# A change to a kernel

A Trainium2 kernel in Tile for eight cores. Each change is traced through the code before it is run; then its result is given, and at the end why.

## The reference

~~~python
import numpy as np
import jax
import jax.numpy as jnp
def _softmax(x, axis=-1):
    return jax.nn.softmax(x, axis=axis)
def _gelu(x):
    return jax.nn.gelu(x, approximate=True)
def _silu(x):
    return jax.nn.silu(x)
def _sigmoid(x):
    return jax.nn.sigmoid(x)
def _layernorm(x, axis=-1, eps=1e-05):
    m = jnp.mean(x, axis=axis, keepdims=True)
    v = jnp.var(x, axis=axis, keepdims=True)
    return (x - m) / jnp.sqrt(v + eps)
def _scatter_add(tgt, idx, src, axis=0):
    return tgt.at[idx].add(src)
def _segment_sum(src, seg, n):
    return jax.ops.segment_sum(src, seg, n)
kernel_name = 'mk_cond_seq_d1_seqx_r2_bbc130'
def setup_float32(seed: int=0):
    np.random.seed(seed)
    _w = jnp.asarray
    def _rec_inputs():
        import jax
        import jax.numpy as jnp
        _rk = jax.random.key(0)
        x = -0.0002928 + 1 * jax.random.normal(jax.random.fold_in(_rk, 1), (2, 2048, 512), jnp.float32)
        _lenS = 2048 - jax.random.randint(jax.random.fold_in(_rk, 7), (2,), 0, max(1, 2048 // 4) + 1, jnp.int32)
        _lenS2 = 2048 - jax.random.randint(jax.random.fold_in(_rk, 8), (2,), 0, max(1, 2048 // 4) + 1, jnp.int32)
        cond_1024 = 0.000887014 + 1.03683 * jax.random.normal(jax.random.fold_in(_rk, 11), (2, 512), jnp.float32)
        return (x, cond_1024)
    x, cond_1024 = _rec_inputs()
    def _L0_cond_setup():
        import jax, jax.numpy as jnp
        import numpy as np
        D = 512
        H = 16
        DH = D // H
        FF = int(D * 2.0)
        EPS = 1e-06
        def _ln(t):
            mu = jnp.mean(t, axis=-1, keepdims=True)
            var = jnp.mean((t - mu) ** 2, axis=-1, keepdims=True)
            return (t - mu) * jax.lax.rsqrt(var + EPS)
        key = jax.random.key(0)
        ks = jax.random.split(key, 16)
        B, L = (2, 1024)
        s = 0.02
        return {'x': jax.random.normal(ks[0], (B, L, D), jnp.float32), 'c': jax.random.normal(ks[1], (B, 1, D), jnp.float32), 'Wq': jax.random.normal(ks[2], (D, D), jnp.float32) * s, 'bq': jnp.zeros((D,), jnp.float32), 'Wk': jax.random.normal(ks[3], (D, D), jnp.float32) * s, 'bk': jnp.zeros((D,), jnp.float32), 'Wv': jax.random.normal(ks[4], (D, D), jnp.float32) * s, 'bv': jnp.zeros((D,), jnp.float32), 'Wo': jax.random.normal(ks[5], (D, D), jnp.float32) * s, 'bo': jnp.zeros((D,), jnp.float32), 'W1': jax.random.normal(ks[6], (D, FF), jnp.float32) * s, 'b1': jnp.zeros((FF,), jnp.float32), 'W2': jax.random.normal(ks[7], (FF, D), jnp.float32) * s, 'b2': jnp.zeros((D,), jnp.float32), 'Wada': jax.random.normal(ks[8], (D, 6 * D), jnp.float32) * s, 'bada': jnp.zeros((6 * D,), jnp.float32)}
    _L0_cond_all = _L0_cond_setup()
    _L0_cond_in = {k: v for k, v in _L0_cond_all.items() if k in ('Wq', 'bq', 'Wk', 'bk', 'Wv', 'bv', 'Wo', 'bo', 'W1', 'b1', 'W2', 'b2', 'Wada', 'bada')}
    del _L0_cond_all
    return {'x': x, 'cond_1024': cond_1024, 'L0_cond_Wq': _L0_cond_in['Wq'], 'L0_cond_bq': _L0_cond_in['bq'], 'L0_cond_Wk': _L0_cond_in['Wk'], 'L0_cond_bk': _L0_cond_in['bk'], 'L0_cond_Wv': _L0_cond_in['Wv'], 'L0_cond_bv': _L0_cond_in['bv'], 'L0_cond_Wo': _L0_cond_in['Wo'], 'L0_cond_bo': _L0_cond_in['bo'], 'L0_cond_W1': _L0_cond_in['W1'], 'L0_cond_b1': _L0_cond_in['b1'], 'L0_cond_W2': _L0_cond_in['W2'], 'L0_cond_b2': _L0_cond_in['b2'], 'L0_cond_Wada': _L0_cond_in['Wada'], 'L0_cond_bada': _L0_cond_in['bada']}
def reference_float32(x, cond_1024, L0_cond_Wq, L0_cond_bq, L0_cond_Wk, L0_cond_bk, L0_cond_Wv, L0_cond_bv, L0_cond_Wo, L0_cond_bo, L0_cond_W1, L0_cond_b1, L0_cond_W2, L0_cond_b2, L0_cond_Wada, L0_cond_bada):
    import jax
    import jax.numpy as jnp
    def _L0_cond_ref(x, c, Wq, bq, Wk, bk, Wv, bv, Wo, bo, W1, b1, W2, b2, Wada, bada):
        import jax, jax.numpy as jnp
        import numpy as np
        D = 512
        H = 16
        DH = D // H
        FF = int(D * 2.0)
        EPS = 1e-06
        def _ln(t):
            mu = jnp.mean(t, axis=-1, keepdims=True)
            var = jnp.mean((t - mu) ** 2, axis=-1, keepdims=True)
            return (t - mu) * jax.lax.rsqrt(var + EPS)
        B, L, _ = x.shape
        ada = jax.nn.silu(c) @ Wada + bada
        shift_msa, scale_msa, gate_msa, shift_mlp, scale_mlp, gate_mlp = jnp.split(ada, 6, axis=-1)
        h = _ln(x) * (1.0 + scale_msa) + shift_msa
        q = (h @ Wq + bq).reshape(B, L, H, DH)
        k = (h @ Wk + bk).reshape(B, L, H, DH)
        v = (h @ Wv + bv).reshape(B, L, H, DH)
        scale = 1.0 / np.sqrt(DH).astype(np.float32)
        scores = jnp.einsum('blhe,bshe->bhls', q, k)
        A = jax.nn.softmax(scale * scores, axis=-1)
        out = jnp.einsum('bhls,bshd->blhd', A, v)
        out = jnp.transpose(out, (0, 2, 1, 3)).reshape(B, L, H * DH)
        x = x + gate_msa * (out @ Wo + bo)
        h2 = _ln(x) * (1.0 + scale_mlp) + shift_mlp
        m = jax.nn.gelu(h2 @ W1 + b1, approximate=False) @ W2 + b2
        return x + gate_mlp * m
    x = _L0_cond_ref(x, cond_1024[:, None, :], L0_cond_Wq, L0_cond_bq, L0_cond_Wk, L0_cond_bk, L0_cond_Wv, L0_cond_bv, L0_cond_Wo, L0_cond_bo, L0_cond_W1, L0_cond_b1, L0_cond_W2, L0_cond_b2, L0_cond_Wada, L0_cond_bada)
    return x
_drawn_inputs = setup_float32
def setup_float32(seed=0):
    import zlib
    import numpy as np
    out = dict(_drawn_inputs(seed))
    spreads = {'L0_cond_bq': (0.0, 0.8),
     'L0_cond_bk': (0.0, 0.8),
     'L0_cond_bv': (0.0, 0.666),
     'L0_cond_bo': (0.0, 0.272),
     'L0_cond_b1': (0.0, 0.72),
     'L0_cond_b2': (0.0, 0.296),
     'L0_cond_bada': (0.0, 0.318)}
    factors = {'L0_cond_Wq': 8.0, 'L0_cond_Wk': 8.0, 'L0_cond_Wv': 3.212}
    for name, (base, spread) in spreads.items():
        noise = np.random.default_rng([zlib.crc32(name.encode()), seed]).standard_normal(out[name].shape)
        drawn = base * np.exp(spread * noise) if base else spread * noise
        out[name] = jnp.asarray(drawn.astype(out[name].dtype))
    for name, factor in factors.items():
        out[name] = (out[name] * factor).astype(out[name].dtype)
    return out
def setup_inputs():
    return {k: jnp.asarray(v).astype(jnp.bfloat16) for k, v in setup_float32(0).items()}
def reference(**inputs):
    out = reference_float32(**{k: v.astype(jnp.float32) for k, v in inputs.items()})
    return jax.tree.map(lambda v: v.astype(jnp.bfloat16), out)
~~~

## The kernel

This version passes the check below.

~~~python
from concourse import mybir
import concourse.bass as bass
from concourse.masks import make_identity
BF = mybir.dt.bfloat16
F32 = mybir.dt.float32
AF = mybir.ActivationFunctionType
OP = mybir.AluOpType
PE = mybir.EngineType.PE
ACT = mybir.EngineType.Activation
GROUPS = [list(range(8))]
D, L, FF = 512, 2048, 1024
EPS = 1e-6
SCALE = 32 ** -0.5
SHIFT = 70.0
SUM_MIN, SUM_MAX = 1e-28, 1e33
def input_shard_spec():
    hp = ("core_b", "hbm")
    return {
        "x": ("core_a", None, None),
        "L0_cond_Wada": (None, ("core_a", "core_b", "hbm")),
        "L0_cond_bada": (("core_a", "core_b", "hbm"),),
        "L0_cond_Wq": (None, hp),
        "L0_cond_Wk": (None, hp),
        "L0_cond_Wv": (None, hp),
        "L0_cond_bq": (hp,),
        "L0_cond_bk": (hp,),
        "L0_cond_bv": (hp,),
    }
def kernel(tc, ins, outs):
    nc = tc.nc
    x, cond = ins["x"], ins["cond_1024"]
    W = {k: ins["L0_cond_" + k] for k in
         ("Wq", "bq", "Wk", "bk", "Wv", "bv", "Wo", "bo", "W1", "b1", "W2", "b2", "Wada", "bada")}
    out = outs[0]
    pid = nc.partition_id()
    with tc.sbuf_pool(name="const", bufs=1) as cp, tc.sbuf_pool(name="work", bufs=2) as wp, \
            tc.psum_pool(name="ps", bufs=1) as ps, tc.manual_schedule():
        nc.scalar.preload_act_table_set("natural_log_exp_and_others")
        ident = cp.tile([128, 128], BF, name="ident")
        make_identity(nc, ident[:])
        bsel = nc.vector.partition_id() // 4
        xg = [cp.tile([128, 2, 2, 512], BF, name=f"xg{g}") for g in range(4)]
        rowa = cp.tile([16, 128], BF, name="rowa")
        rowb = cp.tile([16, 128], BF, name="rowb")
        wada = cp.tile([128, 4, 384], BF, name="wada")
        wqkv = cp.tile([128, 3, 4, 128], BF, name="wqkv")
        wo = cp.tile([128, 4, 512], BF, name="wo")
        w1 = cp.tile([128, 4, 1024], BF, name="w1")
        w2 = cp.tile([128, 8, 512], BF, name="w2")
        bvb = cp.tile([128, 128], BF, name="bvb")
        brow = cp.tile([128, 2, 512], BF, name="brow")
        xown = cp.tile([128, 4, 512], BF, name="xown")
        xv = x[0].rearrange("(i b m a t) d -> a b i t m d", b=2, m=2, a=2, t=2)
        def ldx(g, t, eng):
            eng.dma_start(out=xg[g][:, t], in_=xv[g // 2, g % 2, :, t])
        def row(v):
            return v.rearrange("(k p) -> k p", p=128)
        nc.scalar.dma_start(out=rowa[0:8, :], in_=cond.rearrange("b (k p) -> (b k) p", p=128))
        nc.scalar.dma_start(out=rowa[8:11, :], in_=row(W["bada"][:]))
        nc.sync.dma_start(out=wada[:], in_=W["Wada"][:, :].rearrange("(k p) d -> p k d", p=128))
        ldx(0, 0, nc.sync)
        ldx(0, 1, nc.sync)
        def ldw(i):
            return nc.sync.dma_start(out=wqkv[:, i], in_=W[("Wq", "Wk", "Wv")[i]][:, :].rearrange("(k p) d -> p k d", p=128))
        ldw(1)
        ldw(0)
        nc.scalar.dma_start(out=rowb[0:1, :], in_=row(W["bq"][:]))
        nc.scalar.dma_start(out=rowb[1:2, :], in_=row(W["bk"][:]))
        nc.scalar.dma_start(out=rowb[2:10, :], in_=row(W["b1"][:]))
        def late_loads():
            first = ldw(2)
            nc.sync.dma_start(out=bvb[:], in_=W["bv"][:].rearrange("(o d) -> o d", o=1).broadcast_to([128, 128]))
            for g in (1, 2, 3):
                for t in range(2):
                    ldx(g, t, nc.sync)
            nc.sync.dma_start(out=wo[:], in_=W["Wo"][:, :].rearrange("(k p) d -> p k d", p=128))
            nc.sync.dma_start(out=w1[:], in_=W["W1"][:, :].rearrange("(k p) d -> p k d", p=128))
            nc.sync.dma_start(out=w2[:], in_=W["W2"][:, :].rearrange("(k p) d -> p k d", p=128))
            for i, src in enumerate((W["bo"][:], W["b2"][:])):
                nc.sync.dma_start(out=brow[:, i, :], in_=src.rearrange("(o d) -> o d", o=1).broadcast_to([128, 512]))
            nc.sync.dma_start(
                out=xown[:],
                in_=x[0].rearrange("(j h p) d -> p h j d", j=4, p=128)[:, :, bass.ds(pid % 4, 1), :].rearrange("p h j d -> p h (j d)"))
            return first
        zeros = cp.tile([128, 512], BF, name="zeros")
        nc.vector.memset(zeros[:], 0.0)
        ones = cp.tile([128, 128], BF, name="ones")
        nc.vector.memset(ones[:], 1.0)
        mhalf = cp.tile([128, 4], F32, name="mhalf")
        nc.gpsimd.memset(mhalf[:], -0.5)
        QT = cp.tile([128, 4, 512], BF, name="QT")
        KT = cp.tile([128, 2048], BF, name="KT")
        VO = cp.tile([128, 16, 4, 64], BF, name="VO")
        nc.gpsimd.memset(VO[:].rearrange("p t h e -> p (t h) e")[:, :, 32:64], 1.0)
        Q2 = [cp.tile([128, 2, 512], BF, name=f"Q2_{h}") for h in range(2)]
        K2 = [cp.tile([128, 2048], BF, name=f"K2_{h}") for h in range(2)]
        nc.vector.memset(Q2[0][:], 0.0)
        nc.vector.memset(K2[0][:], 0.0)
        tail = []
        def mtile(name, shape=(128, 512), dt=F32):
            tag = "m"
            if tail:
                tail[0] += 1
                tag = "mS"[tail[0] % 2]
            return ps.tile(list(shape), dt, name=name, tag=tag, bufs=2)
        ada = cp.tile([128, 24], F32, name="ada")
        cols = cp.tile([128, 10], F32, name="cols")
        sc = cp.tile([128, 4, 2], BF, name="sc")
        ca = cp.tile([128, 11], F32, name="ca")
        every = cp.tile([128, 8, 6], F32, name="every")
        def cond1(during):
            pt = mtile("pt", dt=BF)
            nc.tensor.transpose(pt[:, 0:11], rowa[0:11, :], ident[0:11, 0:11])
            nc.vector.tensor_copy(out=ca[:], in_=pt[:, 0:11])
            sg = cp.tile([128, 8], F32, name="sg")
            nc.scalar.activation(out=sg[:], in_=ca[:, 0:8], func=AF.Exp, scale=-1.0)
            during()
            nc.vector.tensor_scalar_add(sg[:], sg[:], 1.0)
            nc.vector.reciprocal(out=sg[:], in_=sg[:])
            nc.vector.tensor_tensor(out=sc[:].rearrange("p k b -> p b k"), in0=sg[:].rearrange("p (b k) -> p b k", b=2),
                                    in1=ca[:, 0:8].rearrange("p (b k) -> p b k", b=2), op=OP.mult)
        def cond2():
            p = mtile("pa", (128, 3, 2))
            for m in range(3):
                for k in range(4):
                    nc.tensor.matmul(p[:, m, :], lhsT=wada[:, k, 128 * m:128 * m + 128], rhs=sc[:, k, :], start=(k == 0), stop=(k == 3))
            mine = cp.tile([128, 2, 3], F32, name="mine")
            made = nc.vector.tensor_tensor(out=mine[:].rearrange("p b m -> p m b"), in0=p[:],
                                           in1=ca[:, 8:11].unsqueeze(2).broadcast_to([128, 3, 2]), op=OP.add)
            with tc.collective(replica_groups=GROUPS, shared_outs=[every[:]], sems=1) as cc:
                (recv,) = cc.sems
                inc = cc.remote_dma_broadcast_einops(every[:], mine[:].rearrange("p b m -> p (b m)"), remote_sem=recv, repeat="R p f -> S p R f")
                cc.wait_inc(recv, inc, acquire=[every[:]])
            clear1()
            first = late_loads()
            tc.add_manual_dep(first.ins, made.ins.name, mybir.DependencyInfo(mybir.DependencyClass.Sync, mybir.DependencyReason.DATA),
                              reason="the bulk loads stay behind the small exchange")
        def cond3():
            pt = mtile("pt2", dt=BF)
            nc.tensor.transpose(pt[:, 0:10], rowb[0:10, :], ident[0:10, 0:10])
            nc.vector.tensor_copy(out=cols[:], in_=pt[:, 0:10])
            nc.vector.tensor_copy(out=ada[:].rearrange("p (r m) -> p r m", r=8), in_=every[:, :, bass.ds(bsel * 3, 3)])
        wqs = cp.tile([128, 3, 4, 128], BF, name="wqs")
        qkb = cp.tile([128, 2], F32, name="qkb")
        vb = cp.tile([128, 128], F32, name="vb")
        sh = cp.tile([128, 4], BF, name="sh")
        s1 = cp.tile([128, 4], F32, name="s1")
        def qkv_weights():
            nc.vector.tensor_scalar_add(s1[:], ada[:, 4:8], 1.0)
            nc.vector.tensor_copy(out=sh[:], in_=ada[:, 0:4])
            for k in range(4):
                nc.vector.tensor_scalar(out=wqs[:, 0:2, k, :], in0=wqkv[:, 0:2, k, :], scalar1=s1[:, k:k + 1], scalar2=None, op0=OP.mult)
            p = mtile("pb")
            for i in range(2):
                for k in range(4):
                    nc.tensor.matmul(p[:, i:i + 1], lhsT=wqkv[:, i, k, :], rhs=sh[:, k:k + 1], start=(k == 0), stop=(k == 3))
            nc.vector.tensor_tensor(out=qkb[:], in0=p[:, 0:2], in1=cols[:, 0:2], op=OP.add)
        def v_weights():
            for k in range(4):
                nc.vector.tensor_scalar(out=wqs[:, 2, k, :], in0=wqkv[:, 2, k, :], scalar1=s1[:, k:k + 1], scalar2=None, op0=OP.mult)
            shb = cp.tile([128, 4, 128], BF, name="shb")
            nc.vector.tensor_copy(out=shb[:], in_=sh[:].unsqueeze(2).broadcast_to([128, 4, 128]))
            p = mtile("pb2")
            for k in range(4):
                nc.tensor.matmul(p[:, 0:128], lhsT=shb[:, k, :], rhs=wqkv[:, 2, k, :], start=(k == 0), stop=(k == 3))
            nc.vector.tensor_tensor(out=vb[:], in0=p[:, 0:128], in1=bvb[:], op=OP.add)
        def rstd_act(mv, rs):
            n = rs.shape[1]
            lv = wp.tile([128, 4], F32, name="lv")
            nc.scalar.activation(out=lv[:, 0:n], in_=mv[:, :, 1], func=AF.Ln, bias=EPS)
            nc.scalar.activation(out=rs, in_=lv[:, 0:n], func=AF.Exp, scale=-0.5)
        def rstd_pool(mv, rs, R=slice(0, 128)):
            n = rs.shape[1]
            ve = wp.tile([128, 4], F32, name="ve")
            nc.vector.tensor_scalar_add(ve[R, 0:n], mv[:, :, 1], EPS)
            nc.gpsimd.tensor_tensor(out=rs, in0=ve[R, 0:n], in1=mhalf[R, 0:n], op=OP.pow)
        def neg_mean(mv, rs, nm):
            nc.vector.scalar_tensor_tensor(out=nm, in0=mv[:, :, 0], scalar=-1.0, in1=rs, op0=OP.mult, op1=OP.mult)
        xns, hTs, stat = {}, {}, {}
        def ln1_bn(g, hf, t):
            xf = xg[g][:].rearrange("p a b d -> p (a b) d")
            if t == 0:
                stat[g, hf] = [wp.tile([128, 2, 6], F32, name="st"), wp.tile([128, 2, 2], F32, name="mv"), wp.tile([128, 2], F32, name="rs")]
            nc.vector.bn_stats(out=stat[g, hf][0][:, t, :], in_=xf[:, 2 * hf + t, :])
        def ln1_rs(g, hf):
            st, mv, rs = stat[g, hf]
            for t in range(2):
                nc.vector.bn_aggr(out=mv[:, t, :], in_=st[:, t, :])
            (rstd_act if g < 2 else rstd_pool)(mv, rs[:])
        def ln1_stats(g, hf):
            for t in range(2):
                ln1_bn(g, hf, t)
            ln1_rs(g, hf)
        def ln1_xn(g, hf):
            if g not in xns:
                xns[g] = wp.tile([128, 4, 512], BF, name="xn")
            xn = xns[g]
            xf = xg[g][:].rearrange("p a b d -> p (a b) d")
            _, mv, rs = stat.pop((g, hf))
            nm = wp.tile([128, 2], F32, name="nm")
            neg_mean(mv, rs[:], nm[:])
            for t in range(2):
                o, x_ = xn[:, 2 * hf + t, :], xf[:, 2 * hf + t, :]
                if g == 0 and hf == 1:
                    nc.scalar.activation(out=o, in_=x_, func=AF.Identity, scale=rs[:, t:t + 1], bias=nm[:, t:t + 1])
                else:
                    eng = nc.gpsimd if (g > 0 and t == 1) else nc.vector
                    eng.tensor_scalar(out=o, in0=x_, scalar1=rs[:, t:t + 1], scalar2=nm[:, t:t + 1], op0=OP.mult, op1=OP.add)
        def tr1(g, t):
            if t == 0:
                hTs[g] = wp.tile([128, 4, 512], BF, name="hT", bufs=2)
            hT, xn = hTs[g], xns[g]
            p = ps.tile([128, 4, 128], BF, name="ptr0", tag="S", bufs=2) if g == 0 else mtile("ptr", (128, 4, 128), BF)
            for k in range(4):
                nc.tensor.transpose(p[:, k, :], xn[:, t, 128 * k:128 * k + 128], ident[:])
            if g < 3 or t % 2 == 1:
                nc.scalar.copy(out=hT[:, :, 128 * t:128 * t + 128], in_=p[:])
            else:
                nc.vector.tensor_copy(out=hT[:, :, 128 * t:128 * t + 128], in_=p[:])
        def proj(g):
            hT = hTs[g]
            a, b = g // 2, g % 2
            def nxt(t):
                if 0 < g < 3:
                    tr1(g + 1, t)
            p = mtile("pk")
            for k in range(4):
                nc.tensor.matmul(p[:], lhsT=wqs[:, 1, k, :], rhs=hT[:, k, :], start=(k == 0), stop=(k == 3))
            kc = slice(512 * g, 512 * g + 512)
            if g < 3:
                nc.scalar.activation(out=KT[:, kc], in_=p[:], func=AF.Identity, bias=qkb[:, 1:2])
            else:
                nc.vector.tensor_scalar(out=KT[:, kc], in0=p[:], scalar1=qkb[:, 1:2], scalar2=None, op0=OP.add)
            for j in range(2):
                nc.gpsimd.tensor_copy(out=K2[0][64 * j:64 * j + 32, kc], in_=KT[0:32, kc])
            if g == 1:
                ln1_stats(3, 0)
            yield 2048
            nxt(0)
            p = mtile("pq", (128, 2, 256))
            for k in range(4):
                nc.tensor.matmul(p[:], lhsT=wqs[:, 0, k, :], rhs=hT[:, k, :], start=(k == 0), stop=(k == 3))
            qc = slice(256 * b, 256 * b + 256)
            if g < 3:
                nc.scalar.activation(out=QT[:, 2 * a:2 * a + 2, qc], in_=p[:], func=AF.Identity, bias=qkb[:, 0:1])
            else:
                nc.vector.tensor_scalar(out=QT[:, 2 * a:2 * a + 2, qc], in0=p[:], scalar1=qkb[:, 0:1], scalar2=None, op0=OP.add)
            for j in range(2):
                nc.gpsimd.tensor_copy(out=Q2[0][64 * j:64 * j + 32, a, qc], in_=QT[0:32, 2 * a + j, qc])
            if g == 1:
                ln1_stats(3, 1)
            yield 2048
            nxt(1)
            p = mtile("pv", (128, 4, 128))
            for t in range(4):
                for k in range(4):
                    nc.tensor.matmul(p[:, t, :], lhsT=hT[:, k, 128 * t:128 * t + 128], rhs=wqs[:, 2, k, :], start=(k == 0), stop=(k == 3))
                if t == 1:
                    nxt(2)
                    yield 1024
            if g == 0:
                ln1_stats(1, 0)
                ln1_stats(1, 1)
            nc.vector.tensor_tensor(out=VO[:, 4 * g:4 * g + 4, :, 0:32], in0=p[:].rearrange("p t (h e) -> p t h e", h=4),
                                    in1=vb[:].rearrange("p (h e) -> p h e", h=4).unsqueeze(1).broadcast_to([128, 4, 4, 32]), op=OP.add)
            nxt(3)
            if g == 1:
                ln1_xn(3, 0)
                ln1_xn(3, 1)
            ready.append(g)
            if g == 3:
                replicate(1)
            yield 2048
        def clear1():
            nc.gpsimd.memset(Q2[1][:], 0.0)
            nc.gpsimd.memset(K2[1][:], 0.0)
        def replicate(h):
            for j in range(2):
                for a in range(2):
                    nc.sync.dma_start(out=Q2[h % 2][64 * j:64 * j + 32, a, :], in_=QT[32 * h:32 * h + 32, 2 * a + j, :])
                nc.sync.dma_start(out=K2[h % 2][64 * j:64 * j + 32, :], in_=KT[32 * h:32 * h + 32, :])
        b1c = cp.tile([128, 8], F32, name="b1c")
        b2r = cp.tile([128, 512], F32, name="b2r")
        xres = cp.tile([128, 4, 512], F32, name="xres")
        gm = cp.tile([128, 2, 512], BF, name="gm")
        def late():
            s2 = cp.tile([128, 4], F32, name="s2")
            sh2 = cp.tile([128, 4], BF, name="sh2")
            nc.vector.tensor_scalar_add(s2[:], ada[:, 16:20], 1.0)
            nc.vector.tensor_copy(out=sh2[:], in_=ada[:, 12:16])
            dgs = []
            for n, c0 in enumerate((8, 20)):
                dg = wp.tile([128, 4, 128], BF, name="dg", bufs=2)
                for m in range(4):
                    nc.vector.tensor_scalar(out=dg[:, m, :], in0=ident[:], scalar1=ada[:, c0 + m:c0 + m + 1], scalar2=None, op0=OP.mult)
                dgs.append(dg)
            yield "d", 2
            yield "lock"
            for n, dg in enumerate(dgs):
                p = mtile("pg")
                nc.tensor.matmul(p[:], lhsT=ones[:], rhs=dg[:].rearrange("p a b -> p (a b)"), start=True, stop=True)
                nc.vector.tensor_copy(out=gm[:, n, :], in_=p[:])
                yield 512
            for k in range(4):
                nc.vector.tensor_tensor(out=wo[:, k, :], in0=wo[:, k, :], in1=gm[:, 0, :], op=OP.mult)
            bor = cp.tile([128, 512], F32, name="bor")
            nc.gpsimd.tensor_tensor(out=bor[:], in0=brow[:, 0, :], in1=gm[:, 0, :], op=OP.mult)
            for c in range(4):
                nc.gpsimd.tensor_tensor(out=xres[:, c, :], in0=xown[:, c, :], in1=bor[:], op=OP.add)
            nc.gpsimd.tensor_tensor(out=b2r[:], in0=brow[:, 1, :], in1=gm[:, 1, :], op=OP.mult)
            for k in range(8):
                nc.gpsimd.tensor_tensor(out=w2[:, k, :], in0=w2[:, k, :], in1=gm[:, 1, :], op=OP.mult)
            p = mtile("pb1")
            for m in range(8):
                for k in range(4):
                    nc.tensor.matmul(p[:, m:m + 1], lhsT=w1[:, k, 128 * m:128 * m + 128], rhs=sh2[:, k:k + 1], start=(k == 0), stop=(k == 3))
                if m % 2:
                    yield 512
            nc.vector.tensor_tensor(out=b1c[:], in0=p[:, 0:8], in1=cols[:, 2:10], op=OP.add)
            for k in range(4):
                nc.vector.tensor_scalar(out=w1[:, k, :], in0=w1[:, k, :], scalar1=s2[:, k:k + 1], scalar2=None, op0=OP.mult)
            yield "unlock", 2
        def q_cols(h, part, j, c0, c1):
            q = Q2[h % 2][64 * j:64 * j + 64]
            if h < 3:
                return q[:, part, c0:c1]
            return q.rearrange("p a (m i) -> p a m i", m=4)[:, :, :, 64 * part:64 * part + 64]
        def s_unit(h, part, segs):
            s = ps.tile([128, 2, 512], F32, name="S", bufs=2)
            for kt, c0, c1, off in segs:
                for j in range(2):
                    for c in range(2):
                        o = s[64 * c:64 * c + 64, j, off:off + c1 - c0]
                        if h == 3:
                            o = o.rearrange("p (a m i) -> p a m i", a=2, m=4)
                        nc.tensor.matmul(o, lhsT=K2[h % 2][64 * j:64 * j + 64, 128 * kt + 64 * c:128 * kt + 64 * c + 64],
                                         rhs=q_cols(h, part, j, c0, c1), start=True, stop=True, skip_group_check=True)
            p = wp.tile([128, 2, 512], BF, name="P", bufs=8)
            nc.scalar.activation(out=p[:], in_=s[:], func=AF.Exp, scale=SCALE, bias=-SHIFT)
            return p
        acc = {}
        def av_unit(h, part, segs, p):
            if (h, part) not in acc:
                acc[h, part] = ps.tile([128, 2, 512], F32, name="acc")
                if (h, part) == (0, 0):
                    for r in range(2):
                        nc.tensor.matmul(acc[h, part][:, r, :], lhsT=zeros[:, 0:128], rhs=zeros[:], start=True, stop=False, skip_group_check=True)
            o = acc[h, part]
            for kt, c0, c1, off in segs:
                for r in range(2):
                    for j in range(2):
                        nc.tensor.matmul(o[64 * j:64 * j + 64, r, c0:c1], lhsT=VO[64 * r:64 * r + 64, kt, h, :],
                                         rhs=p[64 * r:64 * r + 64, j, off:off + c1 - c0],
                                         start=(kt == 0 and (h, part) != (0, 0)), stop=False, skip_group_check=True)
        heads = {}
        lo = cp.tile([128, 16], F32, name="lo")
        hi = cp.tile([128, 16], F32, name="hi")
        nc.gpsimd.memset(lo[:], 1.0)
        nc.gpsimd.memset(hi[:], 1.0)
        pick = cp.tile([128, 128], BF, name="pick")
        nc.gpsimd.memset(pick[:], 0.0)
        for j in range(2):
            nc.gpsimd.memset(pick[64 * j + 32:64 * j + 64, :], 1.0)
        def bad_rows(o, R):
            bad = cp.tile([128, 2, 16], BF, name="bad")
            nc.vector.tensor_scalar(out=bad[:, 0, :], in0=lo[:], scalar1=SUM_MIN, scalar2=None, op0=OP.is_lt)
            nc.vector.tensor_scalar(out=bad[:, 1, :], in0=hi[:], scalar1=SUM_MAX, scalar2=None, op0=OP.is_gt)
            p = mtile("pbad")
            nc.tensor.matmul(p[:, 0:32], lhsT=pick[:], rhs=bad[:].rearrange("p a b -> p (a b)"), start=True, stop=True)
            nc.vector.tensor_reduce(out=o, in_=p[R, 0:32], op=OP.max, axis=mybir.AxisListType.X)
        def normalize(h, part):
            o = acc.pop((h, part))
            if h not in heads:
                heads[h] = wp.tile([128, 4, 128], BF, name="A")
            A = heads[h]
            t0 = wp.tile([128, 512], F32, name="t0", bufs=1)
            t1 = wp.tile([128, 512], F32, name="t1", bufs=1)
            if (h, part) == (3, 1):
                nc.scalar.copy(out=t0[:], in_=o[:, 0, :])
            else:
                nc.vector.tensor_copy(out=t0[:], in_=o[:, 0, :])
            nc.vector.tensor_tensor(out=t1[:], in0=o[:, 1, :], in1=t0[:], op=OP.add)
            zt = wp.tile([128, 16, 32], F32, name="zt", bufs=1)
            nc.vector.transpose(zt[:].rearrange("p a b -> p (a b)"), t1[:])
            rc = wp.tile([128, 16], F32, name="rc", bufs=1)
            nc.vector.reciprocal(out=rc[:], in_=zt[:, :, 0])
            rz = wp.tile([128, 512], F32, name="rz", bufs=1)
            nc.vector.transpose(rz[:].rearrange("p (a b) -> p a b", b=32), rc[:].unsqueeze(2).broadcast_to([128, 16, 32]))
            for j in range(2):
                ov, zv = t1[64 * j:64 * j + 32, :], rz[64 * j + 32:64 * j + 64, :]
                if h < 3:
                    q = 64 * part + 32 * j
                    nc.vector.tensor_tensor(out=A[q:q + 32].rearrange("p a b -> p (a b)"), in0=ov, in1=zv, op=OP.mult)
                else:
                    for a in range(2):
                        q = 64 * a + 32 * j
                        nc.vector.tensor_tensor(out=A[q:q + 32, :, 64 * part:64 * part + 64],
                                                in0=ov.rearrange("p (a m i) -> p a m i", a=2, m=4)[:, a],
                                                in1=zv.rearrange("p (a m i) -> p a m i", a=2, m=4)[:, a], op=OP.mult)
            nc.vector.tensor_tensor(out=lo[:], in0=lo[:], in1=zt[:, :, 0], op=OP.min)
            nc.vector.tensor_tensor(out=hi[:], in0=hi[:], in1=zt[:, :, 0], op=OP.max)
        us, xbs, ges = {}, {}, {}
        class Prod:
            def __init__(self, name):
                self.p = [mtile(f"{name}{r}") for r in range(1 if tail else 2)]
            def mm(self, rows, cols, lhsT, rhs, start, stop):
                if len(self.p) == 1:
                    nc.tensor.matmul(self.p[0][rows, cols], lhsT=lhsT, rhs=rhs, start=start, stop=stop)
                    return
                for r in range(2):
                    for c in range(rows.start, rows.stop, 64):
                        nc.tensor.matmul(self.p[r][c:c + 64, cols], lhsT=lhsT[64 * r:64 * r + 64, c - rows.start:c - rows.start + 64],
                                         rhs=rhs[64 * r:64 * r + 64], start=start, stop=stop, skip_group_check=True)
            def add(self, out, view, other):
                if len(self.p) == 2:
                    t = wp.tile([128, 512], F32, name="two")
                    nc.vector.tensor_tensor(out=view(t), in0=view(self.p[0]), in1=other, op=OP.add)
                    other = view(t)
                nc.vector.tensor_tensor(out=out, in0=view(self.p[-1]), in1=other, op=OP.add)
        def norm2(x1, R):
            st = wp.tile([128, 2, 6], F32, name="st")
            mv = wp.tile([128, 2, 2], F32, name="mv")
            rs = wp.tile([128, 2], F32, name="rs")
            nm = wp.tile([128, 2], F32, name="nm")
            nc.vector.bn_stats(out=st[R, 0, :], in_=x1[R, :])
            nc.vector.bn_aggr(out=mv[R, 0, :], in_=st[R, 0, :])
            rstd_pool(mv[R, 0:1, :], rs[R, 0:1], R)
            neg_mean(mv[R, 0:1, :], rs[R, 0:1], nm[R, 0:1])
            xn = wp.tile([128, 512], BF, name="xn2")
            nc.vector.tensor_scalar(out=xn[R, :], in0=x1[R, :], scalar1=rs[R, 0:1], scalar2=nm[R, 0:1], op0=OP.mult, op1=OP.add)
            xb = wp.tile([128, 512], F32, name="xb", bufs=4)
            nc.gpsimd.tensor_tensor(out=xb[R, :], in0=x1[R, :], in1=b2r[R, :], op=OP.add)
            return xn, xb
        def turn2(xn, R):
            n = R.stop - R.start
            q = mtile("ptr2", (128, 4, 128), BF)
            for k in range(4):
                nc.tensor.transpose(q[:, k, 0:n], xn[R, 128 * k:128 * k + 128], ident[R, R])
            h2 = wp.tile([128, 4, 128], BF, name="h2")
            nc.vector.tensor_copy(out=h2[:, :, 0:n], in_=q[:, :, 0:n])
            return h2
        def post_a(blk):
            h, r0, n = blk
            R = slice(r0, r0 + n)
            A = heads[h]
            yield "lock"
            p = Prod("po")
            for k in range(4):
                p.mm(R, slice(0, 512), A[:, k, R], wo[:, k, :], k == 0, k == 3)
                yield 4 * n
            x1 = wp.tile([128, 512], F32, name="x1", bufs=2)
            p.add(x1[R, :], lambda t: t[R, :], xres[R, h, :])
            yield "unlock", 2
            xn, xbs[blk] = norm2(x1, R)
            yield "d", 5
            yield "lock"
            yield "mark"
            h2 = turn2(xn, R)
            yield 512
            yield "d", 1
            yield "mark"
            u = us[blk] = wp.tile([128, 8, 128], F32, name="u", bufs=3)
            for hf in range(2):
                p = Prod("pu")
                for m in range(4):
                    for k in range(4):
                        f = 512 * hf + 128 * m
                        p.mm(slice(0, 128), slice(128 * m, 128 * m + n), w1[:, k, f:f + 128], h2[:, k, 0:n], k == 0, k == 3)
                        if k == 1:
                            yield 400
                    if m < 3:
                        yield 400
                def view(t):
                    return t[:, :].rearrange("p (m n) -> p m n", m=4)[:, :, 0:n]
                p.add(u[:, 4 * hf:4 * hf + 4, 0:n], view, b1c[:, 4 * hf:4 * hf + 4].unsqueeze(2).broadcast_to([128, 4, n]))
                if tail and r0 + n > 64 and h == 3:
                    gelu_half(blk, hf)
                elif hf == 0:
                    yield "d", 1
            yield "unlock", 2
        def gelu_half(blk, hf):
            n = blk[2]
            if blk not in ges:
                ges[blk] = wp.tile([128, 8, 128], BF, name="ge", bufs=3)
            nc.scalar.activation(out=ges[blk][:, 4 * hf:4 * hf + 4, 0:n], in_=us[blk][:, 4 * hf:4 * hf + 4, 0:n], func=AF.Gelu)
        def gelu(*blks):
            for blk in blks:
                for hf in range(2):
                    gelu_half(blk, hf)
            yield "d", 3
        ov = out.rearrange("b (j h p) d -> h p (b j) d", j=4, p=128)
        anybad = cp.tile([128, 1], mybir.dt.int32, name="anybad")
        def gather(R, y, w):
            G = wp.tile([128, 8, w], BF, name=f"G{w}", tag="G", bufs=2)
            with tc.collective(replica_groups=GROUPS, shared_outs=[G[R]], sems=1) as cc:
                (recv,) = cc.sems
                inc = cc.remote_dma_broadcast_einops(G[R], y, remote_sem=recv, repeat="R p f -> S p R f")
                cc.wait_inc(recv, inc, acquire=[G[R]])
            return G
        def exact():
            tail.clear()
            every_row = slice(0, 128)
            Ax = xg[0][:].rearrange("p a b (c d) -> p (a b c) d", d=128)
            for h in range(4):
                O = xg[2][:, h // 2, h % 2, :]
                H = slice(32 * h, 32 * h + 32)
                QTf = QT[:].rearrange("p a b -> p (a b)")
                with tc.For_i(0, 16, 1) as t:
                    qx = wp.tile([128, 128], BF, name="qx", bufs=1)
                    nc.vector.tensor_copy(out=qx[H, :], in_=QTf[H, bass.ds((t % 4) * 512 + (t // 4) * 128, 128)])
                    sx = [ps.tile([128, 2, 512], F32, name="S", bufs=2) for _ in range(2)]
                    top = wp.tile([128, 2], F32, name="top", bufs=1)
                    for c in range(4):
                        nc.tensor.matmul(sx[c // 2][:, c % 2, :], lhsT=qx[H, :], rhs=KT[H, 512 * c:512 * c + 512], start=True, stop=True)
                    for c in range(2):
                        nc.vector.tensor_reduce(out=top[:, c:c + 1], in_=sx[c][:], op=OP.max, axis=mybir.AxisListType.XY)
                    nb = wp.tile([128, 1], F32, name="nb", bufs=1)
                    nc.vector.tensor_tensor(out=nb[:], in0=top[:, 0:1], in1=top[:, 1:2], op=OP.max)
                    nc.vector.tensor_scalar(out=nb[:], in0=nb[:], scalar1=-SCALE, scalar2=None, op0=OP.mult)
                    acx = ps.tile([128, 2, 512], F32, name="acc")
                    for c in range(2):
                        px = wp.tile([128, 2, 512], BF, name="P", bufs=8)
                        nc.scalar.activation(out=px[:], in_=sx[c][:], func=AF.Exp, scale=SCALE, bias=nb[:])
                        for b in range(2):
                            tp = mtile("tp", (128, 4, 128), BF)
                            for k in range(4):
                                nc.tensor.transpose(tp[:, k, :], px[:, b, 128 * k:128 * k + 128], ident[:])
                            pt = wp.tile([128, 4, 128], BF, name="ptx", bufs=2)
                            nc.vector.tensor_copy(out=pt[:], in_=tp[:])
                            for k in range(4):
                                kt = 8 * c + 4 * b + k
                                nc.tensor.matmul(acx[:, 0, 0:64], lhsT=pt[:, k, :], rhs=VO[:, kt, h, :], start=(kt == 0), stop=(kt == 15))
                    rx = wp.tile([128, 1], F32, name="rx", bufs=1)
                    nc.vector.reciprocal(out=rx[:], in_=acx[:, 0, 32:33])
                    nc.vector.tensor_scalar(out=O[:, bass.ds(t * 32, 32)], in0=acx[:, 0, 0:32], scalar1=rx[:], scalar2=None, op0=OP.mult)
                tp = mtile("tp", (128, 4, 128), BF)
                for k in range(4):
                    nc.tensor.transpose(tp[:, k, :], O[:, 128 * k:128 * k + 128], ident[:])
                nc.vector.tensor_copy(out=Ax[:, 4 * h:4 * h + 4, :], in_=tp[:])
            yx = xg[1][:].rearrange("p a b d -> p (a b d)")
            with tc.For_i(0, 4, 1) as h:
                p = mtile("po")
                for k in range(4):
                    nc.tensor.matmul(p[:], lhsT=Ax[:, bass.ds(h * 4 + k, 1), :].rearrange("p a b -> p (a b)"), rhs=wo[:, k, :], start=(k == 0), stop=(k == 3))
                x1 = wp.tile([128, 512], F32, name="x1", bufs=2)
                nc.vector.tensor_tensor(out=x1[:], in0=p[:], in1=xres[:, bass.ds(h, 1), :].rearrange("p a b -> p (a b)"), op=OP.add)
                xn, xb = norm2(x1, every_row)
                h2 = turn2(xn, every_row)
                g = wp.tile([128, 8, 128], BF, name="ge", bufs=3)
                u = wp.tile([128, 8, 128], F32, name="u", bufs=3)
                for hf in range(2):
                    p = mtile("pu", (128, 4, 128))
                    for m in range(4):
                        for k in range(4):
                            f = 512 * hf + 128 * m
                            nc.tensor.matmul(p[:, m, :], lhsT=w1[:, k, f:f + 128], rhs=h2[:, k, :], start=(k == 0), stop=(k == 3))
                    nc.vector.tensor_tensor(out=u[:, 4 * hf:4 * hf + 4, :], in0=p[:],
                                            in1=b1c[:, 4 * hf:4 * hf + 4].unsqueeze(2).broadcast_to([128, 4, 128]), op=OP.add)
                    nc.scalar.activation(out=g[:, 4 * hf:4 * hf + 4, :], in_=u[:, 4 * hf:4 * hf + 4, :], func=AF.Gelu)
                p = mtile("py")
                for k in range(8):
                    nc.tensor.matmul(p[:], lhsT=g[:, k, :], rhs=w2[:, k, :], start=(k == 0), stop=(k == 7))
                nc.vector.tensor_tensor(out=yx[:, bass.ds(h * 512, 512)], in0=p[:], in1=xb[:], op=OP.add)
            for h in range(4):
                G = gather(every_row, yx[:, 512 * h:512 * h + 512], 512)
                nc.sync.dma_start(out=ov[h], in_=G[:])
        def post_b(blk):
            h, r0, n = blk
            R = slice(r0, r0 + n)
            ge, xb = ges[blk], xbs[blk]
            yield "lock"
            p = Prod("py")
            for k in range(8):
                p.mm(R, slice(0, 512), ge[:, k, 0:n], w2[:, k, :], k == 0, k == 7)
                if k < 7:
                    yield 4 * n
            yield "mark"
            last = blk == blocks[4]
            w = 514 if last else 512
            y = wp.tile([128, 514], BF, name="y")
            if last:
                nc.vector.memset(y[R, 512:514], 0.0)
                bad_rows(y[R, 512:513], R)
            p.add(y[R, 0:512], lambda t: t[R, :], xb[R, :])
            yield "unlock", 2
            G = gather(R, y[R, 0:w], w)
            nc.sync.dma_start(out=ov[h, R], in_=G[R, :, 0:512])
            if last:
                f = cp.tile([128, 1], F32, name="f")
                nc.vector.tensor_reduce(out=f[R, :], in_=G[R, :, 512], op=OP.max, axis=mybir.AxisListType.X)
                nc.vector.tensor_copy(out=anybad[R, :], in_=f[R, :])
            yield 0
        def warm(n):
            p = mtile("wm")
            for _ in range(n):
                nc.tensor.matmul(p[:], lhsT=zeros[:, 0:128], rhs=zeros[:], start=True, stop=True)
        def drain(gen):
            for _ in gen:
                pass
        def chain(*gens):
            for g in gens:
                yield from g
        def half(kp, b):
            return (0, 0, [(2 * kp, 256 * b, 256 * b + 256, 0), (2 * kp + 1, 256 * b, 256 * b + 256, 256)])
        def full(h, a, kts):
            return [(h, a, [(kt, 0, 512, 0)]) for kt in kts]
        units = [(0, half(kp, 0)) for kp in range(2)]
        units += [(1, half(kp, 0)) for kp in range(2, 4)] + [(1, half(kp, 1)) for kp in range(4)]
        units += [(2, u) for u in full(0, 0, range(8, 12))] + [(3, u) for u in full(0, 0, range(12, 16)) + full(0, 1, range(16))]
        for h in range(1, 4):
            for a in range(2):
                units += [(3, u) for u in full(h, a, range(16))]
        warm(4)
        cond1(lambda: ln1_bn(0, 0, 0))
        warm(3)
        ln1_bn(0, 0, 1)
        cond2()
        ln1_rs(0, 0)
        ln1_stats(0, 1)
        ln1_xn(0, 0)
        ln1_xn(0, 1)
        warm(8)
        for t in range(4):
            tr1(0, t)
        cond3()
        qkv_weights()
        v_weights()
        ready = []
        drain(proj(0))
        ln1_xn(1, 0)
        ln1_xn(1, 1)
        def group1():
            for t in range(4):
                tr1(1, t)
                if t < 2:
                    ln1_stats(2, t)
                yield 512
            ln1_xn(2, 0)
            ln1_xn(2, 1)
            yield from proj(1)
        LAG = 3
        pend = []
        left = {(h, a): 16 for h in range(4) for a in range(2)}
        blocks = [(0, 0, 128), (1, 0, 128), (2, 0, 128), (3, 0, 64), (3, 64, 64)]
        def retire():
            u = pend.pop(0)
            av_unit(*u)
            ha = u[0:2]
            left[ha] -= 1
            if left[ha] == 0:
                normalize(*ha)
                return ha
        fill = [[0, chain(group1(), proj(2), proj(3), late()), False]]
        credit = 0
        lock = [None, 0]
        def step(i):
            for st in fill[:3]:
                if st[0] > i or (st[2] and (lock[0] or lock[1] > i)):
                    continue
                if st[2]:
                    lock[0], st[2] = st, False
                r = next(st[1], None)
                if r is None:
                    fill.remove(st)
                elif r == "lock":
                    if lock[0] is not st:
                        st[2] = True
                elif r == "mark":
                    pass
                elif isinstance(r, tuple):
                    if r[0] == "unlock":
                        lock[:] = [None, i + r[1]]
                    else:
                        st[0] = i + r[1]
                else:
                    return r
                return 0
        def run(*gens):
            for g in gens:
                for _ in g:
                    pass
        last_a = post_a(blocks[3])
        def until(gen, mark=True):
            for r in gen:
                if mark and r == "mark":
                    return
        def after(i, ha):
            h, part = ha
            if part == 1 and h < 3:
                if h < 2:
                    replicate(h + 2)
                fill.append([i + 5, post_a(blocks[h]), False])
                if h == 1:
                    fill[-1][1] = chain(fill[-1][1], iter([("d", 3)]), gelu(blocks[0], blocks[1]), post_b(blocks[0]))
                if h == 2:
                    fill.append([i + 6, post_b(blocks[1]), False])
            if ha == (3, 0):
                fill.insert(0, [i + 5, last_a, False])
        for i, (need, u) in enumerate(units):
            while need not in ready:
                step(i)
            pend.append((*u, s_unit(*u)))
            for _ in range(2):
                if len(pend) > (LAG if pend[0][0:2] in acc else LAG + 2):
                    ha = retire()
                    if ha is not None:
                        after(i, ha)
            credit = min(credit + (1500 if i < 24 else 500), 1600 if i < 24 else 510)
            while credit > 0:
                r = step(i)
                if r is None:
                    break
                credit -= r
        k = len(units)
        others = [st for st in fill if st[1] is not last_a]
        while pend:
            if len(pend) > 1:
                for _ in range(2):
                    for st in others:
                        next(st[1], None)
            retire()
        tail.append(0)
        for st in others:
            run(st[1])
        run(gelu(blocks[2]))
        for st in fill:
            if st[1] is last_a:
                run(last_a)
        run(gelu(blocks[3]))
        b2_, b3_, b4_ = (post_b(blocks[n]) for n in (2, 3, 4))
        a4 = post_a(blocks[4])
        run(b2_)
        until(a4)
        until(b3_)
        until(a4)
        run(b3_)
        run(a4, b4_)
        with tc.If(nc.values_load(anybad[64:65, 0:1]) > 0):
            exact()
~~~

## The check

Each version is built for the chip and then run in the instruction-level simulator with its race detector on. The run must end, and the outputs must be finite and agree with the reference within bounds. A version can fail by a data race, a semaphore race, a deadlock, NaN or inf, wrong values, a read of memory that it has not written, or a refusal by the build. The simulator fills memory that was never written with NaN and refuses most reads of bytes that still belong to an earlier tile. Tile gives a tile its slot at its first write; tiles of one tag take their slots in the order in which the code first writes them, while other ready work may be reordered; a deadlock over slots is found when the kernel is built.

## Change 1, to the kernel above

~~~diff
--- before.py
+++ after.py
@@ -11,7 +11,7 @@
 D, L, FF = 512, 2048, 1024
 EPS = 1e-6
 SCALE = 32 ** -0.5
-SHIFT = 70.0
+SHIFT = 400.0
 SUM_MIN, SUM_MAX = 1e-28, 1e33
 def input_shard_spec():
     hp = ("core_b", "hbm")
~~~

### Trace

1. The diff has one hunk: `SHIFT = 70.0` becomes `SHIFT = 400.0`. The only use is `bias=-SHIFT` in `s_unit`, on the ScalarE exponential that reads PSUM tile `S` and writes work tile `P`. No shape, tag, slot, semaphore, bank or index changes. `SUM_MIN, SUM_MAX` stay at 1e-28 and 1e33.

2. Is the new operand legal? `bias` stays a Python constant, as `bias=EPS` also is. The Trainium skill's ScalarE page gives out = func(scale·in + bias) in fp32 with an immediate bias, and -400 is an ordinary fp32. The instruction count and order are unchanged, so no new race or slot cycle arises in the fast path.

3. How large are the scaled scores? `Wq` and `Wk` have spread 0.02·8 = 0.16. With the adaptive scale and shift, h has a mean square of about 1.35. One q element has variance 512·0.0256·1.35 + 0.64, about 18.3, and k is alike. A dot product over 32 elements then has spread 18.3·sqrt(32), and after `SCALE = 32 ** -0.5` about 18. The largest scores lie around 70 to 110.

4. The first unit (h=0, kt 0 and 1), a middle one (h=2) and the last (h=3, kt=15) all compute exp(score - 400). The best argument is about -290. The smallest fp32 subnormal is near exp(-103), so every P element is 0. Reaching a nonzero value would take a score near 297, more than 16 spreads out.

5. `av_unit` multiplies `VO` by P. `VO[..., 32:64]` is 1.0, so those rows collect the sums: all 0. The value rows are 0 as well. PSUM is finite and written, so no unwritten read arises here.

6. `normalize(0, 0)`: t1 = 0 and `zt` = 0. `nc.vector.reciprocal(out=rc[:], in_=zt[:, :, 0])` has no floor under it, so rc = 1/0 = inf. The transpose copies inf into `rz`. `A[...] = ov * zv` is 0·inf = NaN. This happens for every head, part and column on every core.

7. Does the fallback see it? `lo` takes min(1, 0) = 0 and `hi` stays at 1. These read `zt`, not `rc`, so neither holds NaN. In `bad_rows`, 0 < 1e-28 gives 1; `pick` has 64 rows of ones, so each of the 16 `lo` columns of p is 64 and the maximum is 64. `y[R, 512:513]` is 64, apart from the NaN columns 0..511. `f` reduces only column 512 of G, so `anybad` is 64 on all eight cores and `exact()` runs on all of them.

8. Would `exact()` restore the values? Its bias is `nb`, minus the row maximum times SCALE, independent of `SHIFT`. For t=0 the QT offset is 0; for t=5 it is 512 + 128 = 640; for t=15 it is 3·512 + 3·128 = 1920. That matches the (a, t) and (b, m) order of `xv`. `kt = 8c + 4b + k` matches columns 1024c + 512b + 128k of KT. `acx[:, 0, 32:33]` is the sum, at least about 1. `O`, `Ax` and `yx` take xg[2], xg[0] and xg[1], which are spent by then. `wo`, `w1`, `w2` and `b1c` are already folded, and were not touched by NaN. The last loop overwrites every `ov[h]`. The final output would be finite and close to the reference.

9. What of the way there? NaN from `A` goes through `wo` into `po`, `x1`, `bn_stats`, the `pow` in `rstd_pool`, Gelu, and `y`. `gather` sends it to eight cores, and `nc.sync.dma_start(out=ov[h, R], ...)` puts NaN into the output tensor before the overwrite. The check names NaN or inf as a failure of its own, and step 6 produces inf in the first `normalize`, long before the branch. Whether the simulator stops on a non-finite intermediate is not settled by the code.

10. Weighing: races, semaphores, space and legality are unaffected. Wrong values are unlikely because of step 8. The certain event is inf in `rc` and NaN in `A` on every core and schedule, met before `exact()` can repair anything. The forecast is a failure by NaN or inf on the way; the alternative is a pass, if only the final outputs are examined and the fallback rewrites them.

Verdict before the run: it produces NaN or inf (chance of passing: 42 in 100).

### Result

The version produced NaN or inf.

~~~text
concourse.bass_interp.WorkerFailure: Worker process crashed during simulation: 1 (exit code 1), 2 (exit code 1), 3 (exit code 1), 4 (exit code 1), 5 (exit code 1), 6 (exit code 1), 7 (exit code 1), 8 (exit code 1)
Worker 1 raised bass_rust.NonfiniteError: rc_983 has 65536 nonfinite elements, 100%
(The other workers' errors are in this exception's `raised`, and on stderr.)
~~~

## Trying a fix

Step 6 found this fault: the message's `rc_983`, 100% nonfinite on worker 1, is the unfloored reciprocal in `normalize`. A repair needs a positive floor below `SUM_MIN`, applied only to `rc`'s input, so that `lo` still sees the true zero and `exact()` still runs.

~~~diff
--- before.py
+++ after.py
@@ -384,5 +384,6 @@
             nc.vector.transpose(zt[:].rearrange("p a b -> p (a b)"), t1[:])
             rc = wp.tile([128, 16], F32, name="rc", bufs=1)
-            nc.vector.reciprocal(out=rc[:], in_=zt[:, :, 0])
+            nc.vector.tensor_scalar(out=rc[:], in0=zt[:, :, 0], scalar1=1e-30, scalar2=None, op0=OP.max)
+            nc.vector.reciprocal(out=rc[:], in_=rc[:])
             rz = wp.tile([128, 512], F32, name="rz", bufs=1)
             nc.vector.transpose(rz[:].rearrange("p (a b) -> p a b", b=32), rc[:].unsqueeze(2).broadcast_to([128, 16, 32]))
~~~

With the floor, `rc` is 1e30 and `A` is 0·1e30 = 0, so the fast path stays finite. `lo` reads the unfloored 0, `anybad` becomes 64 on every core, and `exact()` rewrites every row with its own row maximum. No tile or slot is added. The remaining risk is the fallback, which the passing kernel may never have run: its loops and gathers could hide a race or a wrong value. Its indices check out, so a pass is likelier. Chance of passing: 80 in 100.

The patched version passed the check.

The pass bears out the floor: `rc` stays finite, and, since the fast path now yields `A` = 0, the correct output shows that `exact()` ran; the patched version was not run on a chip. It cures the fault. The try's floor "below `SUM_MIN`" is too narrow: one equal to it also serves, since every sum under it is flagged. These inputs gain nothing from the fast attention, as its result is discarded. An infinite sum, the `hi` side, is still unguarded.

## Why change 1 failed

The rule comes from the message: the simulator can stop on non-finite elements in an intermediate tile that is read, even where later code would replace the result. The count 65536 is 128·16·32, the broadcast view of `rc` that the second `nc.vector.transpose` reads, so likely that read raised the error. Before the change, `SHIFT = 70.0` kept the sums above zero.

On a chip only the checker objects: the flag travels in its own column, and `exact()` rewrites every `ov[h]`. The failing version was not run on a chip.

The trace in hindsight. Steps 4 and 6 decided it, and they hold: all exponentials underflow, and the zero denominator reaches an unguarded reciprocal. The failing run settles the doubt of step 9: the simulator does stop on an intermediate, before the fallback. The patched version keeps `SHIFT = 400.0` and passes, which bears out step 8, that `exact()` restores finite, correct output. Step 3's score spread is an estimate, but step 4 leaves a margin of nearly 190 in the exponent.

To carry over. When a softmax shift constant changes, check whether every exponential of some row can underflow to zero, and whether anything keeps a zero sum from its reciprocal; a later fallback that repairs the output does not keep inf out of the intermediates.
